# A change to a kernel

A Trainium2 kernel in raw Bass. Each change is traced through the code before it is run; then its result is given, and at the end why.

## The inputs

From the reference program:

~~~python
kernel_name = 'mk_adaln_d1_jaxref_r8_c0a7a7'
~~~

The reference program's inputs, by name, type and shape:

~~~text
L0_attn_qkv: float32 [4, 512, 256]
L0_attn_in_proj: float32 [768, 256]
L0_attn_in_proj_bias: float32 [768]
L0_attn_out_w: float32 [256, 256]
L0_attn_out_b: float32 [256]
L0_attn_alibi_slopes: float32 [16]
L0_ffn_gate_w: float32 [8, 256]
L0_ffn_w1: float32 [704, 256]
L0_ffn_w3: float32 [704, 256]
L0_ffn_w2: float32 [256, 704]
L0_ffn_a1: float32 [8, 16, 256]
L0_ffn_b1: float32 [8, 704, 16]
L0_ffn_a3: float32 [8, 16, 256]
L0_ffn_b3: float32 [8, 704, 16]
L0_ffn_a2: float32 [8, 16, 704]
L0_ffn_b2: float32 [8, 256, 16]
L0_c: float32 [4, 256]
L0_wmod: float32 [256, 1536]
~~~

## The kernel

This version passes the check below. Parts that the changes do not touch are left out, as marked.

~~~python
from contextlib import ExitStack
import concourse.bass as bass
from concourse import mybir
P = 128
ALU = mybir.AluOpType
ACT = mybir.ActivationFunctionType
BF16 = mybir.dt.bfloat16
F32 = mybir.dt.float32
U32 = mybir.dt.uint32
LN_EPS = 1e-5
GATE_FLOOR = 0.25
PROB_FLOOR = 1e-10
LORA_SCALE = 2.0
MASKED = -3e38
LN_SLOPE = 0.6931471805599453 / 2 ** 23
LN_AT_ZERO = (127 - 0.043) * 0.6931471805599453
def adaln_block(nc, x, wqkvT, bqk, bv, woT, bo, slopes, gateT, w13T, w2T, a13T, b13T, a2T, b2T, cT, wmod,
                consts, pos_rows, out):
    B, S, D = x.shape
    H = slopes.shape[0]
    DH = D // H
    F = w2T.shape[0]
    E = gateT.shape[1]
    KT = D // P
    NB = S // P
    G = 4
    NG = H // G
    NF = F // P
    FT = F - NF * P
    NFT = NF + 1
    NQK = 2 * KT
    SCALE = float(DH) ** -0.5
    assert (B, S, D, H, F, E) == (4, 512, 256, 16, 704, 8) and FT == 64 and b13T.shape[0] == P
    R_SLOPE = 6 * DH
    R_POS = R_SLOPE + 3
    R_NORM = R_SLOPE + 6
    R_ALL = R_SLOPE + 9
    Q_PART = (0, 0, 1, 0, 1, 2)
    K_PART = (0, 1, 0, 2, 1, 0)
    WIDTH1, WIDTH2 = (128, 256, 384, 512), (512, 384, 256, 128)
    START2 = (0, 512, 1024, 896)
    COLS = 1280
    def pair_units(kind, p):
        h = 2 * p
        if kind == "p1":
            return [[(h, 3, 0)], [(h, 2, 0), (h, 0, 384)], [(h + 1, 3, 0)], [(h + 1, 2, 0), (h + 1, 0, 384)], [(h, 1, 0), (h + 1, 1, 256)]]
        return [[(h, 2, 0), (h + 1, 2, 256)], [(h, 0, 0)], [(h, 1, 0), (h, 3, 384)], [(h + 1, 0, 0)], [(h + 1, 1, 0), (h + 1, 3, 384)]]
    PAIRS, LEAD = H // 2, 4
    UNITS = 5
    units = []
    for p in range(PAIRS + LEAD):
        p2 = [("p2", (p - LEAD) * UNITS + i, u) for i, u in enumerate(pair_units("p2", p - LEAD))] if p >= LEAD else []
        p1 = [("p1", p * UNITS + i, u) for i, u in enumerate(pair_units("p1", p))] if p < PAIRS else []
# ... lines 54 to 57 left out
    place = {(kind, i): n for n, (kind, i, _) in enumerate(units)}
    NS = 2 * NFT
    HS = S // 2
    def attention_steps(engine, alone):
        late = {"act": {"p1": 2.1 if alone else 1.1, "p2": 0.4}, "dve": {"p1": 0.5}}.get(engine, {})
        floor_late, sum_late, norm_late = (3.6, 5.9, 8.2) if alone else (2.6, 3.9, 4.8)
        steps = []
        if alone and engine in ("pe", "act", "dve"):
            steps += [(5.3, "gates", 0)] if engine != "dve" else []
            steps += [] if engine == "pe" else [(len(units) + (2.1 if engine == "act" else 1.9), "statistics", 0)]
        for n, (kind, i, parts) in enumerate(units):
            if engine in ("pe", "act") or kind == "p1":
                steps.append((n + late.get(kind, 0), kind, (n, i, parts)))
        for p in range(PAIRS):
            end1, end2 = place["p1", UNITS * p + 4], place["p2", UNITS * p + 4]
            if engine == "dve":
# ... lines 74 to 85 left out
        return steps
    def ffn_steps(engine, alone):
        steps = []
        own = engine == "pe"
# ... lines 90 to 106 left out
    FIRST_BASE, STEP = (-9, -6, 1.1), 8.2
    def merged(engine, attention, ffn):
        return sorted((attention_steps(engine, not ffn) if attention else []) + (ffn_steps(engine, not attention) if ffn else []),
                      key=lambda step: step[0])
    def ring(ffn):
        return (0, 1, 2) if ffn else (0, 1, 2, 4, 5)
    with ExitStack() as ctx:
        def sb(name, shape, dt=F32):
            return ctx.enter_context(nc.sbuf_tensor(name, shape, dt))
        ps = ctx.enter_context(nc.psum_tensor("ps", [P, 8, 512], F32))
        ATT_BANK, FFN_BANK, T_BANK, OUT_BANK = 3, 4, 6, 7
        scratch = nc.dram_tensor("qk_scratch", (NQK * P, 3, S), BF16, kind="Internal").ap()
# ... lines 119 to 122 left out
        wqkv = sb("wqkv", [P, KT, 3 * D])
# ... lines 124 to 129 left out
        b_qk, b_v, b_o = sb("b_qk", [P, NQK]), sb("b_v", [P, D]), sb("b_o", [P, D])
        c_t, c_silu = sb("c_t", [P, KT, B]), sb("c_silu", [P, KT, B])
        mod_t = sb("mod_t", [P, 4, KT, B])
        gates = sb("gates", [P, B, 2, D])
# ... lines 134 to 137 left out
        mv1, rstd1 = sb("mv1", [P, B * NB, 2]), sb("rstd1", [P, B * NB])
# ... lines 139 to 141 left out
        xhat1, xhat2 = sb("xhat1", [P, NB, D]), sb("xhat2", [P, NB, D])
        modc = sb("modc", [P, 2, 2, KT])
        hT, h2T = sb("hT", [P, KT, S]), sb("h2T", [P, KT, S])
        QA, KA = sb("QA", [P, H, S], BF16), sb("KA", [P, H, S], BF16)
# ... lines 146 to 151 left out
        NPROB = 6
# ... lines 153 to 157 left out
        qk_p = early[:, 0:NQK * 3 * S // 2].bitcast(BF16).rearrange("p (t c n) -> p t c n", t=NQK, c=3)
        qk_f = early[:, 3072:3072 + 2 * S].rearrange("p (t n) -> p t n", t=2)
        qk_r = early[:, 4096:4096 + S]
# ... lines 161 to 170 left out
        select = route[0:B, 3072:3072 + B * P].rearrange("p (b n) -> p b n", b=B)
        g_abs, g_sgn, g_all = [route[0:B, c:c + 2 * D] for c in (3584, 4096, 4608)]
        sil, gw, tm = sb("sil", [P, 2, HS]), sb("gw", [P, 2, HS]), sb("tm", [P, 2, HS])
        act1, act2, gsum = sb("act1", [P, 2, HS]), sb("act2", [P, 2, HS]), sb("gsum", [P, 2, HS])
        per = dict(
            gbias_ready=1, x_biased=NB,
            ln1_now=2, ln1_xhat=NB, h1T_ps=KT, h1T_ready=KT,
            ln2_stat=NB, ln2_aggr=NB, ln2_veps=1, ln2_bits=1, ln2_log=1, ln2_seed=1, ln2_poly=8, ln2_xhat=NB, h2T_ps=KT, h2T_ready=KT,
            mod1_now=1, mod2_now=1, qk_ps=NQK, qk_evac=NQK, qk_hi=NQK, qk_res=NQK, qk_mid=NQK, qk_parts=NQK, v_ps=NB, v_ready=NB,
            vsuf_mid=1, vsuf_ready=1, q_out=16, k_out=16, rows_landed=16 * 12,
            p1_ps=UNITS * PAIRS, p1_max=UNITS * PAIRS, p1_done=UNITS * PAIRS, zbits_ready=NG, log_ready=NG, lse_first=NG, zinv_ready=NG,
            log_poly=6 * NG, lse_ready=NG, lse_hi=NG, lse_res=NG, lse_mid=NG, lse_parts=NG,
            lse_ps=NG, lse_evac=NG, lse_landed=48 * NG, p2_ps=UNITS * PAIRS, p2_exp=UNITS * PAIRS, p2_ready=H, pv_ps=NG, att_ready=NG,
            y_ps=NB, y_gated=NB, x1_ready=NB,
            logit_ps=1, logit_ready=1, top_ready=NB, topi_ready=NB, topf_ready=1, rdiff_ready=1, rexp_ready=1,
            rsum_ready=1, rw_ready=1, pick_ready=3, pick_ps=3, pickT_ready=4, pickd_ready=1, pickw_ready=2, u_ps=2, um_ready=4,
# ... lines 187 to 191 left out
                        f"{first}_seed": 1, f"{first}_poly": 8})
        once = """const_in x_in x_rest_in c_in wmod_in wmod_rest_in wqkv_in small_in rows_in out_w_in zero_done ffn_in cs_ready select_ready
            mod_ps mod_evac modt_ready gate_ps gate_abs gate_sgn gate_neg gate_floor gate_rows gate_wide gates_ready sl_1 sl_2 sl_3 sl_4 sl_5
            slope_wide bq_scaled const_ready""".split()
        s = {n: ctx.enter_context(nc.semaphore(n)) for n in [*per, *once]}
        block = ctx.enter_context(nc.Block())
        def wait(eng, name, b, k):
            eng.wait_ge(s[name], b * per[name] + k)
        def wait_apart(eng, name, b, k):
            value = b * per[name] + k
            if not isinstance(b, int):
                value = eng.to_reg(value)
            eng.wait_ge(s["const_ready"], 2)
            eng.wait_ge(s[name], value)
        def tile_cols(f):
            return (f * 2 * P, P) if f < NF else (NF * 2 * P, FT)
        def of_step(n):
            f, half = n % NFT, n // NFT
            return f, slice(half * HS, (half + 1) * HS), FFN_BANK + n % 2, n % 2, P if f < NF else FT
        @block.sync
        def _(sp):
            def load(dst, src, name):
                sp.dma_start(dst, src).then_inc(s[name], 16)
            xv = x.rearrange("b (i p) d -> p (b i) d", p=P)
            load(xs[:, 0:NB, :], xv[:, 0:NB, :], "x_in")
# ... lines 217 to 228 left out
            load(xs[:, NB:, :], xv[:, NB:, :], "x_rest_in")
            sp.wait_ge(s["slope_wide"], 6)
            for i in range(3):
                load(QA[R_SLOPE + i:R_SLOPE + i + 1, :, :], slope_w[:, i, :], "rows_in")
                load(KA[R_POS + i:R_POS + i + 1, :, :], slope_w[:, 3 + i, :], "rows_in")
            def regroup(b):
                for side, name in ((0, "q_out"), (1, "k_out")):
                    wait(sp, "qk_parts", b, (side + 1) * KT)
                    sp.dma_start(scratch[side * D:(side + 1) * D].rearrange("(t p) c q -> p t c q", p=P),
                                 qk_p[:, side * KT:(side + 1) * KT, :, :]).then_inc(s[name], 16)
                for side, name, dst, parts in ((0, "q_out", QA, Q_PART), (1, "k_out", KA, K_PART)):
                    wait(sp, name, b, 16)
                    src = scratch[side * D:(side + 1) * D].rearrange("(h d) c q -> d h c q", d=DH)
                    for r, part in enumerate(parts):
                        sp.dma_start(dst[r * DH:(r + 1) * DH, :, :], src[:, :, part, :]).then_inc(s["rows_landed"], 16)
            def run(ba, bf):
                for _, kind, n in merged("sp", ba is not None, bf is not None):
                    if kind == "norm_t":
                        wait(sp, "lse_evac", ba, n + 1)
                        for i in range(3):
                            sp.dma_start(QA[R_NORM + i:R_NORM + i + 1, n * G:(n + 1) * G, :],
                                         lse_t[i * G * NB:(i + 1) * G * NB, :]).then_inc(s["lse_landed"], 16)
                    elif kind == "result":
                        for i in (2 * n, 2 * n + 1):
                            wait(sp, "o_ready", bf, i + 1)
                            sp.dma_start(out[bf, i * P:(i + 1) * P, :], xs[:, bf * NB + i, :]).then_inc(s["store_done"], 16)
            regroup(0)
            run(0, None)
# ... lines 257 to 259 left out
            run(None, B - 1)
            sp.wait_ge(s["store_done"], B * per["store_done"])
        @block.gpsimd
        def _(pool):
            def load(dst, src, name):
                pool.dma_start(dst, src).then_inc(s[name], 16)
            wmod_v = wmod.rearrange("(k p) n -> p k n", p=P)
            load(wmod_s[:, :, 0:2 * D], wmod_v[:, :, 0:2 * D], "wmod_in")
# ... lines 268 to 286 left out
            def front(b):
                wait(pool, "v_ready", b, NB)
                nc.gpsimd.tensor_tensor(Vsuf[:, 1], V[:, 2], V[:, 3], ALU.add).then_inc(s["vsuf_mid"], 1)
                wait(pool, "vsuf_mid", b, 1)
                nc.gpsimd.tensor_tensor(Vsuf[:, 0], V[:, 1], Vsuf[:, 1], ALU.add).then_inc(s["vsuf_ready"], 1)
            def bias_of_y(b):
                nc.gpsimd.tensor_tensor(gbias, gates[:, b, 0, :], b_o[:], ALU.mult).then_inc(s["gbias_ready"], 1)
                wait(pool, "gbias_ready", b, 1)
                for i in range(NB):
                    nc.gpsimd.tensor_tensor(xs[:, b * NB + i, :], xs[:, b * NB + i, :], gbias, ALU.add).then_inc(s["x_biased"], 1)
            def routing(b):
                wait(pool, "pickT_ready", b, 2)
                nc.gpsimd.tensor_tensor(pickw[:, 2, :], pickT[:, 1, :], pickT[:, 0, :], ALU.subtract).then_inc(s["pickd_ready"], 1)
                wait(pool, "pickT_ready", b, 4)
                for k in range(2):
                    nc.gpsimd.tensor_tensor(pickw[:, k, :], pickT[:, k, :], pickT[:, 2 + k, :], ALU.mult).then_inc(s["pickw_ready"], 1)
            def ffn(b):
                routing(b)
                for n in range(NS):
                    f, cols, _, turn, m = of_step(n)
                    wait(pool, "fa_act", b, n + 1)
                    if n >= 1:
                        wait(pool, "gsum_ready", b, n)
                    nc.gpsimd.tensor_tensor(gw[0:m, 0, :], act1[0:m, turn, :], pickT[0:m, 2, cols], ALU.mult).then_inc(s["gw_ready"], 1)
                    wait(pool, "fb_act", b, n + 1)
                    nc.gpsimd.tensor_tensor(gw[0:m, 1, :], act2[0:m, turn, :], pickT[0:m, 3, cols], ALU.mult).then_inc(s["gw_ready"], 1)
                    wait(pool, "gw_ready", b, 2 * n + 2)
                    nc.gpsimd.tensor_tensor(gsum[0:m, turn, :], gw[0:m, 0, :], gw[0:m, 1, :], ALU.add).then_inc(s["gsum_ready"], 1)
            front(0)
            pool.wait_ge(s["gates_ready"], B)
            bias_of_y(0)
            with pool.Fori(0, B - 1) as b:
# ... lines 319 to 323 left out
        def _(act):
            def seed(tag, b, cols):
                wait(act, f"{tag}_log", b, 1)
                nc.scalar.activation(rstd0[:, 0:cols], logv[:, 0:cols], ACT.Exp, scale=-0.5).then_inc(s[f"{tag}_seed"], 1)
            def modulate(b, n, dst, bank):
                wait(act, f"mod{n}_now", b, 1)
                for k in range(KT):
                    wait(act, f"h{n}T_ps", b, k + 1)
                    nc.scalar.activation(dst[:, k, :], ps[:, bank + k, :], ACT.Identity, scale=modc[:, n - 1, 1, k:k + 1],
                                         bias=modc[:, n - 1, 0, k:k + 1]).then_inc(s[f"h{n}T_ready"], 1)
            def evacuate_qk(b, t):
                wait(act, "qk_ps", b, t + 1)
                if t >= 2:
                    wait(act, "qk_res", b, t - 1)
                nc.scalar.activation(qk_f[:, t % 2, :], ps[:, (t + 2) % 4, :], ACT.Identity, bias=b_qk[:, t:t + 1],
                                     scale=SCALE if t < KT else 1.0).then_inc(s["qk_evac"], 1)
            def routing(b):
                wait(act, "rdiff_ready", b, 1)
                nc.scalar.activation(rexp[:], rdiff[:], ACT.Exp).then_inc(s["rexp_ready"], 1)
                for k in range(3):
                    bank = (5, 3, 5)[k]
                    wait(act, "pick_ps", b, k + 1)
                    nc.scalar.copy(pickT[:, k, :], ps[:, bank, :]).then_inc(s["pickT_ready"], 1)
                nc.scalar.activation(pickT[:, 3, :], ps[:, 5, :], ACT.Identity, scale=-1.0, bias=half_c[:]).then_inc(s["pickT_ready"], 1)
            def run(ba, bf):
                banks = ring(bf is not None)
                for _, kind, n in merged("act", ba is not None, bf is not None):
                    if kind == "p1":
                        at, i, parts = n
                        wait(act, "p1_max", ba, i + 1)
                        for h, blk, c in parts:
                            scores = ps[:, banks[at % len(banks)], c:c + WIDTH1[blk]]
                            last = nc.scalar.activation(scores, scores, ACT.Exp, scale=-1.0, bias=shift[:, h, blk:blk + 1],
                                                        accum_out=zsum[:, h, blk:blk + 1])
                        last.then_inc(s["p1_done"], 1)
                    elif kind == "gates":
                        for b in range(B):
                            act.wait_ge(s["gate_wide"], b + 1)
                            nc.scalar.copy(gates[:, b].rearrange("p a d -> p (a d)"), ps[:, 6 + b % 2, :]).then_inc(s["gates_ready"], 1)
                    elif kind == "statistics":
                        seed("ln1b", 0, (B - 1) * NB)
                    elif kind == "norm":
                        wait(act, "log_ready", ba, n + 1)
                        nc.scalar.activation(zinv[:], logz[:], ACT.Exp, scale=-1.0).then_inc(s["zinv_ready"], 1)
                    elif kind == "norm_t":
                        wait(act, "lse_ps", ba, n + 1)
                        if n >= 1:
                            wait(act, "lse_landed", ba, 48 * n)
                        nc.scalar.copy(lse_t[:], ps[:, ATT_BANK, :].bitcast(BF16)[0:3 * G * NB, 0:P]).then_inc(s["lse_evac"], 1)
                    elif kind == "p2":
                        at, i, parts = n
                        p, u = i // UNITS, i % UNITS
                        slot = 2 * p % NPROB
                        wait(act, "p2_ps", ba, i + 1)
                        if 2 * p >= NPROB:
                            wait(act, "pv_ps", ba, (2 * p - NPROB) // G + 1)
                        if u:
                            v = u - 1
                            nc.scalar.activation(prob[:, slot + v // 2, (v % 2) * 512:(v % 2 + 1) * 512], ps[:, banks[at % len(banks)], :],
                                                 ACT.Exp).then_inc(s["p2_exp"], 1)
                        else:
                            nc.scalar.activation(prob[:, slot:slot + 2, 1024:1280], ps[:, banks[at % len(banks)], :].rearrange("p (h n) -> p h n", h=2),
                                                 ACT.Exp).then_inc(s["p2_exp"], 1)
                    elif kind == "pv":
                        wait(act, "pv_ps", ba, n + 1)
                        nc.scalar.copy(att[:, n, :], ps[:, ATT_BANK, :]).then_inc(s["att_ready"], 1)
                    elif kind in ("first", "second"):
                        f, cols, bank, turn, m = of_step(n)
                        slot, x_ = (0, "fa") if kind == "first" else (1, "fb")
                        wait(act, x_ + "_ps", bf, n + 1)
                        if n >= 1:
                            wait(act, x_ + "_act", bf, n)
                        nc.scalar.activation(sil[0:m, slot, :], ps[0:m, bank, 0:HS], ACT.Tanh, scale=0.5).then_inc(s[x_ + "_tanh"], 1)
            act.wait_ge(s["c_in"], 16)
            nc.scalar.activation(c_silu[:], c_t[:], ACT.Silu).then_inc(s["cs_ready"], 1)
            seed("ln1a", 0, NB)
            modulate(0, 1, hT, 0)
            for t in range(NQK):
                evacuate_qk(0, t)
            run(0, None)
            with act.Fori(0, B - 1) as b:
                modulate(b + 1, 1, hT, 0)
                seed("ln2", b, NB)
                for t in range(NQK):
                    evacuate_qk(b + 1, t)
                modulate(b, 2, h2T, FFN_BANK)
                routing(b)
                run(b + 1, b)
            seed("ln2", B - 1, NB)
            modulate(B - 1, 2, h2T, FFN_BANK)
            routing(B - 1)
            run(None, B - 1)
        @block.vector
        def _(dve):
            def row_stats(tag, b, first, count, mv, rstd):
                v, bits, lg, r0, a, e = [t_[:, 0:count] for t_ in (veps, vbits, logv, rstd0, ra, re)]
                for i in range(count):
                    nc.vector.bn_stats(stats[:, i, :], xs[:, first + i, :]).then_inc(s[f"{tag}_stat"], 1)
                for i in range(count):
                    wait_apart(dve, f"{tag}_stat", b, i + 1)
                    nc.vector.bn_aggr(mv[:, i, :], stats[:, i, :]).then_inc(s[f"{tag}_aggr"], 1)
                wait(dve, f"{tag}_aggr", b, count)
                nc.vector.tensor_scalar(v, mv[:, :, 1], LN_EPS, None, ALU.add).then_inc(s[f"{tag}_veps"], 1)
                wait(dve, f"{tag}_veps", b, 1)
                nc.vector.tensor_copy(bits, v.bitcast(U32)).then_inc(s[f"{tag}_bits"], 1)
                wait(dve, f"{tag}_bits", b, 1)
                nc.vector.tensor_scalar(lg, bits, LN_SLOPE, -LN_AT_ZERO, ALU.mult, ALU.add).then_inc(s[f"{tag}_log"], 1)
                poly = f"{tag}_poly"
                wait(dve, f"{tag}_seed", b, 1)
                nc.vector.tensor_tensor(a, r0, r0, ALU.mult).then_inc(s[poly], 1)
                wait(dve, poly, b, 1)
                nc.vector.tensor_tensor(a, a, v, ALU.mult).then_inc(s[poly], 1)
                wait(dve, poly, b, 2)
                nc.vector.tensor_scalar(e, a, -1.0, 1.0, ALU.mult, ALU.add).then_inc(s[poly], 1)
                wait(dve, poly, b, 3)
                nc.vector.tensor_scalar(a, e, 35 / 128, 5 / 16, ALU.mult, ALU.add).then_inc(s[poly], 1)
                wait(dve, poly, b, 4)
                nc.vector.tensor_tensor(a, a, e, ALU.mult).then_inc(s[poly], 1)
                wait(dve, poly, b, 5)
                nc.vector.scalar_tensor_tensor(out=a, in0=a, scalar=3 / 8, in1=e, op0=ALU.add, op1=ALU.mult).then_inc(s[poly], 1)
                wait(dve, poly, b, 6)
                nc.vector.scalar_tensor_tensor(out=a, in0=a, scalar=1 / 2, in1=e, op0=ALU.add, op1=ALU.mult).then_inc(s[poly], 1)
                wait(dve, poly, b, 7)
                nc.vector.scalar_tensor_tensor(out=rstd[:, 0:count], in0=a, scalar=1.0, in1=r0, op0=ALU.add, op1=ALU.mult).then_inc(s[poly], 1)
                wait(dve, poly, b, 8)
            def normalise(b, n, xhat, mv, rstd):
                for i in range(NB):
                    nc.vector.tensor_scalar(xhat[:, i, :], xs[:, b * NB + i, :], mv[:, i, 0:1], rstd[:, i:i + 1],
                                            ALU.subtract, ALU.mult).then_inc(s[f"ln{n}_xhat"], 1)
            def mod_of(b, n):
                nc.vector.tensor_copy(modc[:, n - 1].rearrange("p a k -> p (a k)"),
                                      mod_t[:, 2 * n - 2:2 * n].rearrange("p a k b -> p (a k) b")[:, :, b]).then_inc(s[f"mod{n}_now"], 1)
            def split_qk(b, t):
                wait(dve, "qk_evac", b, t + 1)
                nc.vector.tensor_copy(qk_p[:, t, 0, :], qk_f[:, t % 2, :]).then_inc(s["qk_hi"], 1)
                wait(dve, "qk_hi", b, t + 1)
                nc.vector.tensor_tensor(qk_r, qk_f[:, t % 2, :], qk_p[:, t, 0, :], ALU.subtract).then_inc(s["qk_res"], 1)
                wait(dve, "qk_res", b, t + 1)
                nc.vector.tensor_copy(qk_p[:, t, 1, :], qk_r).then_inc(s["qk_mid"], 1)
                wait(dve, "qk_mid", b, t + 1)
                nc.vector.tensor_tensor(qk_p[:, t, 2, :], qk_r, qk_p[:, t, 1, :], ALU.subtract).then_inc(s["qk_parts"], 1)
            def evacuate_v(b):
                for i in range(NB):
                    wait(dve, "v_ps", b, i // 2 * 2 + 2)
                    nc.vector.tensor_tensor(V[:, i, :, 0:DH], ps[:, 2 + i // 2, (i % 2) * D:(i % 2 + 1) * D].rearrange("p (h d) -> p h d", h=H),
                                            b_v[:].rearrange("p (h d) -> p h d", h=H), ALU.add).then_inc(s["v_ready"], 1)
            def routing(b):
                wait(dve, "logit_ps", b, 1)
                nc.vector.tensor_copy(logit[:].rearrange("p i e -> p (i e)"), ps[:, 5, 0:NB * E]).then_inc(s["logit_ready"], 1)
                wait_apart(dve, "logit_ready", b, 1)
                for i in range(NB):
                    nc.vector.max(top[:, i, :], logit[:, i, :]).then_inc(s["top_ready"], 1)
                for i in range(NB):
                    wait_apart(dve, "top_ready", b, i + 1)
                    nc.vector.max_index(top_i[:, i, :], top[:, i, :], logit[:, i, :]).then_inc(s["topi_ready"], 1)
                nc.vector.tensor_tensor(rdiff[:], top[:, :, 1], top[:, :, 0], ALU.subtract).then_inc(s["rdiff_ready"], 1)
                wait(dve, "topi_ready", b, NB)
                nc.vector.tensor_copy(top_f[:], top_i[:, :, 0:2]).then_inc(s["topf_ready"], 1)
                wait(dve, "topf_ready", b, 1)
                for k in range(2):
                    for i in range(NB):
                        last = nc.vector.tensor_scalar(pick[:, k, i, :], ecol, top_f[:, i, k:k + 1], LORA_SCALE, ALU.is_equal, ALU.mult)
                    last.then_inc(s["pick_ready"], 1)
                wait(dve, "rexp_ready", b, 1)
                nc.vector.tensor_scalar(rsum[:], rexp[:], 1.0, 2.0, ALU.add, ALU.mult).then_inc(s["rsum_ready"], 1)
                wait(dve, "rsum_ready", b, 1)
                nc.vector.reciprocal(rw[:], rsum[:]).then_inc(s["rw_ready"], 1)
                wait(dve, "rw_ready", b, 1)
                for i in range(NB):
                    last = nc.vector.tensor_scalar(pick[:, 2, i, :], ecol, 0.0, rw[:, i:i + 1], ALU.mult, ALU.add)
                last.then_inc(s["pick_ready"], 1)
                wait(dve, "u_ps", b, 2)
                wait(dve, "pickT_ready", b, 1)
                for k in range(2):
                    nc.vector.tensor_tensor(um[:, k, :], ps[:, 6 + k, :], pickT[:, 0, :], ALU.mult).then_inc(s["um_ready"], 1)
                wait(dve, "pickd_ready", b, 1)
                for k in range(2):
                    nc.vector.tensor_tensor(um[:, 2 + k, :], ps[:, 6 + k, :], pickw[:, 2, :], ALU.mult).then_inc(s["um_ready"], 1)
            def run(ba, bf):
                banks = ring(bf is not None)
                for _, kind, n in merged("dve", ba is not None, bf is not None):
# ... lines 505 to 512 left out
                    elif kind == "norm":
                        z = zsum[:, G * n:G * (n + 1), :].rearrange("p h i -> p (h i)")
                        wait(dve, "p1_done", ba, 2 * UNITS * (n + 1))
                        nc.vector.tensor_copy(zbits[:], z.bitcast(U32)).then_inc(s["zbits_ready"], 1)
                        wait(dve, "zbits_ready", ba, n + 1)
# ... lines 518 to 545 left out
                    elif kind == "floor":
                        slot = n % NPROB
                        wait(dve, "p2_exp", ba, UNITS * (n // 2) + 3 + 2 * (n % 2))
                        nc.vector.tensor_scalar(prob[:, slot, :], prob[:, slot, :], PROB_FLOOR, None, ALU.max).then_inc(s["p2_ready"], 1)
                    elif kind == "statistics":
# ... lines 551 to 565 left out
                    elif kind in ("first", "second"):
# ... lines 567 to 575 left out
                        h3 = ps[:, bank, HS:2 * HS] if f < NF else ps[FT:2 * FT, bank, 0:HS]
                        nc.vector.tensor_tensor(dst[0:m, turn, :], h3, sil[m0:m0 + m, slot, :], ALU.mult).then_inc(s[x_ + "_act"], 1)
                    elif kind == "weigh":
                        cols = slice(n * HS, (n + 1) * HS)
# ... lines 580 to 592 left out
                            nc.vector.tensor_tensor(osb[:, i % 2, :], ps[:, OUT_BANK, (i % 2) * D:(i % 2 + 1) * D], gates[:, bf, 1, :],
                                                    ALU.mult).then_inc(s["o_gated"], 1)
                        for i in (2 * n, 2 * n + 1):
                            wait(dve, "o_gated", bf, i + 1)
                            nc.vector.tensor_tensor(xs[:, bf * NB + i, :], xs[:, bf * NB + i, :], osb[:, i % 2, :],
                                                    ALU.add).then_inc(s["o_ready"], 1)
            dve.wait_ge(s["small_in"], 80)
            nc.vector.tensor_copy(slope_p[:, 0:1], slope[:]).then_inc(s["sl_1"], 1)
            dve.wait_ge(s["sl_1"], 1)
            nc.vector.tensor_tensor(slope_r[:, 0:1], slope[:], slope_p[:, 0:1], ALU.subtract).then_inc(s["sl_2"], 1)
            dve.wait_ge(s["sl_2"], 1)
            nc.vector.tensor_copy(slope_p[:, 1:2], slope_r[:, 0:1]).then_inc(s["sl_3"], 1)
            dve.wait_ge(s["sl_3"], 1)
            nc.vector.tensor_tensor(slope_p[:, 2:3], slope_r[:, 0:1], slope_p[:, 1:2], ALU.subtract).then_inc(s["sl_4"], 1)
            dve.wait_ge(s["sl_4"], 1)
            dve.wait_ge(s["const_in"], 16)
            for i in range(3):
                for sign in (1.0, -1.0):
                    nc.vector.tensor_scalar(slope_w[:, i if sign > 0 else 3 + i, :], slope_p[:, i:i + 1].to_broadcast([H, S]),
                                            sign, None, ALU.mult).then_inc(s["slope_wide"], 1)
            nc.vector.tensor_scalar(b_qk[:, 0:KT], b_qk[:, 0:KT], SCALE, None, ALU.mult).then_inc(s["bq_scaled"], 1)
            nc.vector.tensor_copy(ident_b[:], ident).then_inc(s["const_ready"], 1)
            nc.vector.tensor_copy(kmask_b[:], kmask).then_inc(s["const_ready"], 1)
            nc.vector.tensor_copy(select, const[0:B, 0:B].rearrange("p (b o) -> p b o", o=1).to_broadcast([B, B, P])).then_inc(s["select_ready"], 1)
            dve.wait_ge(s["x_in"], 16)
            dve.wait_ge(s["zero_done"], 6)
            dve.wait_ge(s["const_ready"], 2)
            dve.wait_ge(s["bq_scaled"], 1)
            row_stats("ln1a", 0, 0, NB, mv1[:, 0:NB], rstd1[:, 0:NB])
            normalise(0, 1, xhat1, mv1, rstd1)
            mods = ps[:, 4, 0:4 * KT * B].rearrange("p (a k b) -> p a k b", a=4, k=KT)
            for a in range(2):
                dve.wait_ge(s["mod_ps"], 1)
                nc.vector.tensor_scalar(mod_t[:, a], mods[:, a], float(a % 2), None, ALU.add).then_inc(s["modt_ready"], 1)
            dve.wait_ge(s["modt_ready"], 2)
            mod_of(0, 1)
            for t in range(NQK):
                split_qk(0, t)
            evacuate_v(0)
            for a in (2, 3):
                dve.wait_ge(s["mod_ps"], 2)
                nc.vector.tensor_scalar(mod_t[:, a], mods[:, a], float(a % 2), None, ALU.add).then_inc(s["modt_ready"], 1)
            dve.wait_ge(s["gate_ps"], 1)
            g = ps[0:B, 5, :]
# ... lines 637 to 642 left out
            dve.wait_ge(s["gate_floor"], 1)
            nc.vector.scalar_tensor_tensor(out=g_all, in0=g_sgn, scalar=-1.0, in1=g_abs, op0=ALU.add, op1=ALU.mult).then_inc(s["gate_rows"], 1)
            dve.wait_ge(s["gate_rows"], 1)
            run(0, None)
            with dve.Fori(0, B - 1) as b:
                nc.vector.tensor_copy(mv_now[:], mv1[:, bass.ds((b + 1) * NB, NB), 0:1]).then_inc(s["ln1_now"], 1)
                nc.vector.tensor_copy(rstd_now[:], rstd1[:, bass.ds((b + 1) * NB, NB)]).then_inc(s["ln1_now"], 1)
                mod_of(b + 1, 1)
                wait(dve, "ln1_now", b, 2)
                normalise(b + 1, 1, xhat1, mv_now, rstd_now)
                row_stats("ln2", b, b * NB, NB, mv2, rstd2)
                normalise(b, 2, xhat2, mv2, rstd2)
                mod_of(b, 2)
                for t in range(NQK):
                    split_qk(b + 1, t)
                evacuate_v(b + 1)
                routing(b)
                run(b + 1, b)
            wait_apart(dve, "x1_ready", B - 1, NB)
            row_stats("ln2", B - 1, (B - 1) * NB, NB, mv2, rstd2)
            normalise(B - 1, 2, xhat2, mv2, rstd2)
# ... lines 664 to 667 left out
        def _(pe):
            mm = nc.tensor.matmul
            def transposes(b, n, xhat, bank):
                for k in range(KT):
                    for i in range(NB):
                        wait(pe, f"ln{n}_xhat", b, i + 1)
                        last = nc.tensor.transpose(ps[:, bank + k, i * P:(i + 1) * P], xhat[:, i, k * P:(k + 1) * P], ident)
                    last.then_inc(s[f"h{n}T_ps"], 1)
            def front(b):
                transposes(b, 1, xhat1, 0)
                wait(pe, "h1T_ready", b, KT)
                for t in range(NQK):
                    for k in range(KT):
                        last = mm(ps[:, (t + 2) % 4, :], wqkv[:, k, t * P:(t + 1) * P], hT[:, k, :], start=k == 0, stop=k == KT - 1)
                    last.then_inc(s["qk_ps"], 1)
                wait(pe, "qk_evac", b, 2)
                for i in range(NB):
                    for k in range(KT):
                        last = mm(ps[:, 2 + i // 2, (i % 2) * D:(i % 2 + 1) * D], hT[:, k, i * P:(i + 1) * P],
                                  wqkv[:, k, 2 * D:3 * D], start=k == 0, stop=k == KT - 1)
                    last.then_inc(s["v_ps"], 1)
            def targets(n):
                f, _, bank, _, _ = of_step(n)
                c0, _ = tile_cols(f)
                return [(ps[:, bank, 0:HS], c0), (ps[:, bank, HS:2 * HS], c0 + P)][:2 if f < NF else 1]
            def base(b, n, j):
                f, cols, bank, _, _ = of_step(n)
                if n == 1 and j == 0:
                    wait(pe, "pickT_ready", b, 4)
                if n >= 2 and j == 0:
                    wait(pe, "fb_act", b, n - 1)
                if j < len(targets(n)):
                    dst, c0 = targets(n)[j]
                    for k in range(KT):
                        mm(dst, w13[:, k, c0:c0 + P], h2T[:, k, cols], start=j == 0 and k == 0, stop=True, skip_group_check=True)
# ... lines 703 to 737 left out
            def run(ba, bf):
                banks = ring(bf is not None)
                norms, sums = 0, 0
                for _, kind, n in merged("pe", ba is not None, bf is not None):
                    if kind in ("p1", "p2"):
                        at, i, parts = n
                        if at == 0:
                            wait(pe, "rows_landed", ba, per["rows_landed"])
                            wait(pe, "v_ready", ba, NB)
                            wait(pe, "qk_evac", ba, NQK)
                        if at >= len(banks):
                            was, j, _ = units[at - len(banks)]
                            wait(pe, "p1_done" if was == "p1" else "p2_exp", ba, j + 1)
                    if kind == "p1":
                        for h, blk, c in parts:
                            last = mm(ps[:, banks[at % len(banks)], c:c + WIDTH1[blk]], QA[0:R_NORM, h, blk * P:(blk + 1) * P],
                                      KA[0:R_NORM, h, 0:WIDTH1[blk]], start=True, stop=True)
                        last.then_inc(s["p1_ps"], 1)
                    elif kind == "p2":
                        if i % (2 * UNITS) == 0:
                            wait(pe, "lse_landed", ba, 48 * (i // (2 * UNITS) + 1))
                        for h, blk, c in parts:
                            mm(ps[:, banks[at % len(banks)], c:c + P], ident_b[:], kmask_b[:], start=True, stop=True)
                            last = mm(ps[:, banks[at % len(banks)], c:c + WIDTH2[blk]], KA[0:R_ALL, h, blk * P:(blk + 1) * P], QA[0:R_ALL, h, blk * P:S],
                                      start=False, stop=True, skip_group_check=True)
                        last.then_inc(s["p2_ps"], 1)
                    elif kind == "gates":
                        for b in range(B):
                            if b >= 2:
                                pe.wait_ge(s["gates_ready"], b - 1)
                            mm(ps[:, 6 + b % 2, :], select[:, b, :], g_all, start=True, stop=True).then_inc(s["gate_wide"], 1)
                    elif kind == "norm_t":
                        wait_apart(pe, "lse_parts", ba, n + 1)
                        if norms:
                            wait(pe, "lse_evac", ba, norms)
                        if sums:
                            wait(pe, "att_ready", ba, sums)
# ... lines 775 to 777 left out
                    elif kind == "pv":
                        n, part = n
                        if part == 0:
# ... lines 781 to 784 left out
                            else:
                                wait(pe, "vsuf_ready", ba, 1)
                            sums += 1
                            for i in range(NB - 1):
# ... lines 789 to 801 left out
                    elif kind == "y":
                        if bf is None:
                            pe.wait_ge(s["out_w_in"], 64)
                        wait(pe, "att_ready", ba, NG)
                        wait(pe, "p2_exp", ba, UNITS * PAIRS)
                        for i in range(NB):
                            for g in range(NG):
# ... lines 809 to 832 left out
                        last.then_inc(s["down_ps"], 1)
                    elif kind == "result":
                        wait(pe, "tm_ready", bf, n + 1)
                        for i in range(2):
                            mm(ps[:, OUT_BANK, i * D:(i + 1) * D], tm[:, 0, i * P:(i + 1) * P], b2[:], start=False, stop=True,
                               skip_group_check=True).then_inc(s["o_ps"], 1)
            pe.wait_ge(s["const_ready"], 2)
            pe.wait_ge(s["wmod_in"], 16)
            pe.wait_ge(s["cs_ready"], 1)
            def modulation(a, chunk):
                for t in range(KT):
                    for k in range(KT):
                        last = mm(ps[:, 4, (a * KT + t) * B:(a * KT + t + 1) * B], wmod_s[:, k, chunk * D + t * P:chunk * D + (t + 1) * P],
                                  c_silu[:, k, :], start=k == 0, stop=k == KT - 1)
                return last
            modulation(0, 0)
            modulation(1, 1).then_inc(s["mod_ps"], 1)
            pe.wait_ge(s["wqkv_in"], 16)
            front(0)
            pe.wait_ge(s["wmod_rest_in"], 16)
            pe.wait_ge(s["modt_ready"], 2)
            modulation(2, 3)
            modulation(3, 4).then_inc(s["mod_ps"], 1)
            for n, chunk in enumerate((2, 5)):
                for k in range(KT):
                    last = mm(ps[0:B, 5, n * D:(n + 1) * D], c_silu[:, k, :], wmod_s[:, k, chunk * D:(chunk + 1) * D], start=k == 0, stop=k == KT - 1)
            last.then_inc(s["gate_ps"], 1)
            pe.wait_ge(s["rows_in"], 16 * 15)
            pe.wait_ge(s["select_ready"], 1)
            pe.wait_ge(s["modt_ready"], 4)
            pe.wait_ge(s["gate_rows"], 1)
            run(0, None)
            pe.wait_ge(s["ffn_in"], 128)
            pe.wait_ge(s["small_in"], 80)
            with pe.Fori(0, B - 1) as b:
                wait(pe, "y_gated", b, NB)
# ... lines 869 to 874 left out
_OUT = (4, 512, 256)
def kernel(L0_attn_qkv, L0_attn_in_proj, L0_attn_in_proj_bias, L0_attn_out_w, L0_attn_out_b, L0_attn_alibi_slopes, L0_ffn_gate_w,
# ... lines 877 to 885 left out
    E, R, D = a["a1"].shape
    F = a["w1"].shape[0]
    def pair(u, v):
        cuts = list(range(0, F, 128))
        return np.concatenate([m[:, n:n + 128] for n in cuts for m in (u, v)], axis=1)
    def ranks(w):
        return w.transpose(0, 2, 1).reshape(E * R, w.shape[1])
# ... lines 893 to 907 left out
    for name, v in arrays.items():
        v = np.ascontiguousarray(v)
        feed[f"in_{name}"] = v
        args.append(nc.dram_tensor(f"in_{name}", v.shape, mybir.dt.from_np(v.dtype), kind="ExternalInput").ap())
    args.append(nc.dram_tensor("result", _OUT, F32, kind="ExternalOutput").ap())
# ... lines 913 to 915 left out
~~~

## The check

Each version is built for the chip and then run in the instruction-level simulator with its race detector on. The run must end, and the outputs must be finite and agree with the reference within bounds. A version can fail by a data race, a semaphore race, a deadlock, NaN or inf, wrong values, a read of memory that it has not written, or a refusal by the build. The simulator fills memory that was never written with NaN and refuses most reads of bytes that still belong to an earlier tile.

## Change 1, to the kernel above

~~~diff
--- before.py
+++ after.py
@@ -63,8 +63,8 @@
         floor_late, sum_late, norm_late = (3.6, 5.9, 8.2) if alone else (2.6, 3.9, 4.8)
         steps = []
         if alone and engine in ("pe", "act", "dve"):
-            steps += [(5.3, "gates", 0)] if engine != "dve" else []
-            steps += [] if engine == "pe" else [(len(units) + (2.1 if engine == "act" else 1.9), "statistics", 0)]
+            steps += [] if engine == "dve" else [(20 + 4 * b + (1.5 if engine == "act" else 0), "gates", b) for b in range(B)]
+            steps += [] if engine == "pe" else [(len(units) + (4.9 if engine == "act" else 4.7), "statistics", 0)]
         for n, (kind, i, parts) in enumerate(units):
             if engine in ("pe", "act") or kind == "p1":
                 steps.append((n + late.get(kind, 0), kind, (n, i, parts)))
@@ -177,7 +177,7 @@
             ln1_now=2, ln1_xhat=NB, h1T_ps=KT, h1T_ready=KT,
             ln2_stat=NB, ln2_aggr=NB, ln2_veps=1, ln2_bits=1, ln2_log=1, ln2_seed=1, ln2_poly=8, ln2_xhat=NB, h2T_ps=KT, h2T_ready=KT,
             mod1_now=1, mod2_now=1, qk_ps=NQK, qk_evac=NQK, qk_hi=NQK, qk_res=NQK, qk_mid=NQK, qk_parts=NQK, v_ps=NB, v_ready=NB,
-            vsuf_mid=1, vsuf_ready=1, q_out=16, k_out=16, rows_landed=16 * 12,
+            vsuf_mid=1, vsuf_ready=1, parts_out=16 * NQK, rows_a_landed=16 * 12, rows_b_landed=16 * 12,
             p1_ps=UNITS * PAIRS, p1_max=UNITS * PAIRS, p1_done=UNITS * PAIRS, zbits_ready=NG, log_ready=NG, lse_first=NG, zinv_ready=NG,
             log_poly=6 * NG, lse_ready=NG, lse_hi=NG, lse_res=NG, lse_mid=NG, lse_parts=NG,
             lse_ps=NG, lse_evac=NG, lse_landed=48 * NG, p2_ps=UNITS * PAIRS, p2_exp=UNITS * PAIRS, p2_ready=H, pv_ps=NG, att_ready=NG,
@@ -195,12 +195,13 @@
             slope_wide bq_scaled const_ready""".split()
         s = {n: ctx.enter_context(nc.semaphore(n)) for n in [*per, *once]}
         block = ctx.enter_context(nc.Block())
+        QK_ORDER = (0, 2, 1, 3)
         def wait(eng, name, b, k):
             eng.wait_ge(s[name], b * per[name] + k)
         def wait_apart(eng, name, b, k):
-            value = b * per[name] + k
-            if not isinstance(b, int):
-                value = eng.to_reg(value)
+            if isinstance(b, int):
+                return wait(eng, name, b, k)
+            value = eng.to_reg(b * per[name] + k)
             eng.wait_ge(s["const_ready"], 2)
             eng.wait_ge(s[name], value)
         def tile_cols(f):
@@ -232,15 +233,19 @@
                 load(QA[R_SLOPE + i:R_SLOPE + i + 1, :, :], slope_w[:, i, :], "rows_in")
                 load(KA[R_POS + i:R_POS + i + 1, :, :], slope_w[:, 3 + i, :], "rows_in")
             def regroup(b):
-                for side, name in ((0, "q_out"), (1, "k_out")):
-                    wait(sp, "qk_parts", b, (side + 1) * KT)
-                    sp.dma_start(scratch[side * D:(side + 1) * D].rearrange("(t p) c q -> p t c q", p=P),
-                                 qk_p[:, side * KT:(side + 1) * KT, :, :]).then_inc(s[name], 16)
-                for side, name, dst, parts in ((0, "q_out", QA, Q_PART), (1, "k_out", KA, K_PART)):
-                    wait(sp, name, b, 16)
-                    src = scratch[side * D:(side + 1) * D].rearrange("(h d) c q -> d h c q", d=DH)
-                    for r, part in enumerate(parts):
-                        sp.dma_start(dst[r * DH:(r + 1) * DH, :, :], src[:, :, part, :]).then_inc(s["rows_landed"], 16)
+                for half in range(KT):
+                    wait(sp, "qk_parts", b, 2 * half + 2)
+                    for side in range(2):
+                        t = side * KT + half
+                        sp.dma_start(scratch[t * P:(t + 1) * P], qk_p[:, t, :, :]).then_inc(s["parts_out"], 16)
+                for half, landed in ((0, "rows_a_landed"), (1, "rows_b_landed")):
+                    wait(sp, "parts_out", b, 32 * KT if half else 32)
+                    heads = slice(half * H // 2, (half + 1) * H // 2)
+                    for side, dst, parts in ((0, QA, Q_PART), (1, KA, K_PART)):
+                        t = side * KT + half
+                        src = scratch[t * P:(t + 1) * P].rearrange("(h d) c q -> d h c q", d=DH)
+                        for r, part in enumerate(parts):
+                            sp.dma_start(dst[r * DH:(r + 1) * DH, heads, :], src[:, :, part, :]).then_inc(s[landed], 16)
             def run(ba, bf):
                 for _, kind, n in merged("sp", ba is not None, bf is not None):
                     if kind == "norm_t":
@@ -331,12 +336,15 @@
                     wait(act, f"h{n}T_ps", b, k + 1)
                     nc.scalar.activation(dst[:, k, :], ps[:, bank + k, :], ACT.Identity, scale=modc[:, n - 1, 1, k:k + 1],
                                          bias=modc[:, n - 1, 0, k:k + 1]).then_inc(s[f"h{n}T_ready"], 1)
-            def evacuate_qk(b, t):
-                wait(act, "qk_ps", b, t + 1)
-                if t >= 2:
-                    wait(act, "qk_res", b, t - 1)
-                nc.scalar.activation(qk_f[:, t % 2, :], ps[:, (t + 2) % 4, :], ACT.Identity, bias=b_qk[:, t:t + 1],
-                                     scale=SCALE if t < KT else 1.0).then_inc(s["qk_evac"], 1)
+            def evacuate_qk(b, n, t):
+                wait(act, "qk_ps", b, n + 1)
+                scale = SCALE if t < KT else 1.0
+                nc.scalar.activation(qk_p[:, t, 0, :], ps[:, (n + 2) % 4, :], ACT.Identity, bias=b_qk[:, t:t + 1],
+                                     scale=scale).then_inc(s["qk_hi"], 1)
+                if n >= 2:
+                    wait(act, "qk_res", b, n - 1)
+                nc.scalar.activation(qk_f[:, n % 2, :], ps[:, (n + 2) % 4, :], ACT.Identity, bias=b_qk[:, t:t + 1],
+                                     scale=scale).then_inc(s["qk_evac"], 1)
             def routing(b):
                 wait(act, "rdiff_ready", b, 1)
                 nc.scalar.activation(rexp[:], rdiff[:], ACT.Exp).then_inc(s["rexp_ready"], 1)
@@ -357,9 +365,8 @@
                                                         accum_out=zsum[:, h, blk:blk + 1])
                         last.then_inc(s["p1_done"], 1)
                     elif kind == "gates":
-                        for b in range(B):
-                            act.wait_ge(s["gate_wide"], b + 1)
-                            nc.scalar.copy(gates[:, b].rearrange("p a d -> p (a d)"), ps[:, 6 + b % 2, :]).then_inc(s["gates_ready"], 1)
+                        act.wait_ge(s["gate_wide"], n + 1)
+                        nc.scalar.copy(gates[:, n].rearrange("p a d -> p (a d)"), ps[:, 6 + n % 2, :]).then_inc(s["gates_ready"], 1)
                     elif kind == "statistics":
                         seed("ln1b", 0, (B - 1) * NB)
                     elif kind == "norm":
@@ -398,14 +405,15 @@
             nc.scalar.activation(c_silu[:], c_t[:], ACT.Silu).then_inc(s["cs_ready"], 1)
             seed("ln1a", 0, NB)
             modulate(0, 1, hT, 0)
-            for t in range(NQK):
-                evacuate_qk(0, t)
+            act.wait_ge(s["bq_scaled"], 1)
+            for n, t in enumerate(QK_ORDER):
+                evacuate_qk(0, n, t)
             run(0, None)
             with act.Fori(0, B - 1) as b:
                 modulate(b + 1, 1, hT, 0)
                 seed("ln2", b, NB)
-                for t in range(NQK):
-                    evacuate_qk(b + 1, t)
+                for n, t in enumerate(QK_ORDER):
+                    evacuate_qk(b + 1, n, t)
                 modulate(b, 2, h2T, FFN_BANK)
                 routing(b)
                 run(b + 1, b)
@@ -453,14 +461,15 @@
             def mod_of(b, n):
                 nc.vector.tensor_copy(modc[:, n - 1].rearrange("p a k -> p (a k)"),
                                       mod_t[:, 2 * n - 2:2 * n].rearrange("p a k b -> p (a k) b")[:, :, b]).then_inc(s[f"mod{n}_now"], 1)
-            def split_qk(b, t):
-                wait(dve, "qk_evac", b, t + 1)
-                nc.vector.tensor_copy(qk_p[:, t, 0, :], qk_f[:, t % 2, :]).then_inc(s["qk_hi"], 1)
-                wait(dve, "qk_hi", b, t + 1)
-                nc.vector.tensor_tensor(qk_r, qk_f[:, t % 2, :], qk_p[:, t, 0, :], ALU.subtract).then_inc(s["qk_res"], 1)
-                wait(dve, "qk_res", b, t + 1)
+            def split_qk(b, n, t):
+                wait(dve, "qk_evac", b, n + 1)
+                wait(dve, "qk_hi", b, n + 1)
+                if n:
+                    wait(dve, "qk_parts", b, n)
+                nc.vector.tensor_tensor(qk_r, qk_f[:, n % 2, :], qk_p[:, t, 0, :], ALU.subtract).then_inc(s["qk_res"], 1)
+                wait(dve, "qk_res", b, n + 1)
                 nc.vector.tensor_copy(qk_p[:, t, 1, :], qk_r).then_inc(s["qk_mid"], 1)
-                wait(dve, "qk_mid", b, t + 1)
+                wait(dve, "qk_mid", b, n + 1)
                 nc.vector.tensor_tensor(qk_p[:, t, 2, :], qk_r, qk_p[:, t, 1, :], ALU.subtract).then_inc(s["qk_parts"], 1)
             def evacuate_v(b):
                 for i in range(NB):
@@ -596,6 +605,9 @@
                             wait(dve, "o_gated", bf, i + 1)
                             nc.vector.tensor_tensor(xs[:, bf * NB + i, :], xs[:, bf * NB + i, :], osb[:, i % 2, :],
                                                     ALU.add).then_inc(s["o_ready"], 1)
+            dve.wait_ge(s["x_in"], 16)
+            row_stats("ln1a", 0, 0, NB, mv1[:, 0:NB], rstd1[:, 0:NB])
+            normalise(0, 1, xhat1, mv1, rstd1)
             dve.wait_ge(s["small_in"], 80)
             nc.vector.tensor_copy(slope_p[:, 0:1], slope[:]).then_inc(s["sl_1"], 1)
             dve.wait_ge(s["sl_1"], 1)
@@ -614,20 +626,15 @@
             nc.vector.tensor_copy(ident_b[:], ident).then_inc(s["const_ready"], 1)
             nc.vector.tensor_copy(kmask_b[:], kmask).then_inc(s["const_ready"], 1)
             nc.vector.tensor_copy(select, const[0:B, 0:B].rearrange("p (b o) -> p b o", o=1).to_broadcast([B, B, P])).then_inc(s["select_ready"], 1)
-            dve.wait_ge(s["x_in"], 16)
             dve.wait_ge(s["zero_done"], 6)
-            dve.wait_ge(s["const_ready"], 2)
-            dve.wait_ge(s["bq_scaled"], 1)
-            row_stats("ln1a", 0, 0, NB, mv1[:, 0:NB], rstd1[:, 0:NB])
-            normalise(0, 1, xhat1, mv1, rstd1)
             mods = ps[:, 4, 0:4 * KT * B].rearrange("p (a k b) -> p a k b", a=4, k=KT)
             for a in range(2):
                 dve.wait_ge(s["mod_ps"], 1)
                 nc.vector.tensor_scalar(mod_t[:, a], mods[:, a], float(a % 2), None, ALU.add).then_inc(s["modt_ready"], 1)
             dve.wait_ge(s["modt_ready"], 2)
             mod_of(0, 1)
-            for t in range(NQK):
-                split_qk(0, t)
+            for n, t in enumerate(QK_ORDER):
+                split_qk(0, n, t)
             evacuate_v(0)
             for a in (2, 3):
                 dve.wait_ge(s["mod_ps"], 2)
@@ -653,8 +660,8 @@
                 row_stats("ln2", b, b * NB, NB, mv2, rstd2)
                 normalise(b, 2, xhat2, mv2, rstd2)
                 mod_of(b, 2)
-                for t in range(NQK):
-                    split_qk(b + 1, t)
+                for n, t in enumerate(QK_ORDER):
+                    split_qk(b + 1, n, t)
                 evacuate_v(b + 1)
                 routing(b)
                 run(b + 1, b)
@@ -676,9 +683,9 @@
             def front(b):
                 transposes(b, 1, xhat1, 0)
                 wait(pe, "h1T_ready", b, KT)
-                for t in range(NQK):
+                for n, t in enumerate(QK_ORDER):
                     for k in range(KT):
-                        last = mm(ps[:, (t + 2) % 4, :], wqkv[:, k, t * P:(t + 1) * P], hT[:, k, :], start=k == 0, stop=k == KT - 1)
+                        last = mm(ps[:, (n + 2) % 4, :], wqkv[:, k, t * P:(t + 1) * P], hT[:, k, :], start=k == 0, stop=k == KT - 1)
                     last.then_inc(s["qk_ps"], 1)
                 wait(pe, "qk_evac", b, 2)
                 for i in range(NB):
@@ -742,9 +749,11 @@
                     if kind in ("p1", "p2"):
                         at, i, parts = n
                         if at == 0:
-                            wait(pe, "rows_landed", ba, per["rows_landed"])
+                            wait(pe, "rows_a_landed", ba, per["rows_a_landed"])
                             wait(pe, "v_ready", ba, NB)
                             wait(pe, "qk_evac", ba, NQK)
+                        if at == place["p1", UNITS * PAIRS // 2]:
+                            wait(pe, "rows_b_landed", ba, per["rows_b_landed"])
                         if at >= len(banks):
                             was, j, _ = units[at - len(banks)]
                             wait(pe, "p1_done" if was == "p1" else "p2_exp", ba, j + 1)
@@ -762,10 +771,9 @@
                                       start=False, stop=True, skip_group_check=True)
                         last.then_inc(s["p2_ps"], 1)
                     elif kind == "gates":
-                        for b in range(B):
-                            if b >= 2:
-                                pe.wait_ge(s["gates_ready"], b - 1)
-                            mm(ps[:, 6 + b % 2, :], select[:, b, :], g_all, start=True, stop=True).then_inc(s["gate_wide"], 1)
+                        if n >= 2:
+                            pe.wait_ge(s["gates_ready"], n - 1)
+                        mm(ps[:, 6 + n % 2, :], select[:, n, :], g_all, start=True, stop=True).then_inc(s["gate_wide"], 1)
                     elif kind == "norm_t":
                         wait_apart(pe, "lse_parts", ba, n + 1)
                         if norms:
@@ -836,7 +844,6 @@
                         for i in range(2):
                             mm(ps[:, OUT_BANK, i * D:(i + 1) * D], tm[:, 0, i * P:(i + 1) * P], b2[:], start=False, stop=True,
                                skip_group_check=True).then_inc(s["o_ps"], 1)
-            pe.wait_ge(s["const_ready"], 2)
             pe.wait_ge(s["wmod_in"], 16)
             pe.wait_ge(s["cs_ready"], 1)
             def modulation(a, chunk):
@@ -848,6 +855,7 @@
             modulation(0, 0)
             modulation(1, 1).then_inc(s["mod_ps"], 1)
             pe.wait_ge(s["wqkv_in"], 16)
+            pe.wait_ge(s["const_in"], 16)
             front(0)
             pe.wait_ge(s["wmod_rest_in"], 16)
             pe.wait_ge(s["modt_ready"], 2)
@@ -859,6 +867,7 @@
             last.then_inc(s["gate_ps"], 1)
             pe.wait_ge(s["rows_in"], 16 * 15)
             pe.wait_ge(s["select_ready"], 1)
+            pe.wait_ge(s["const_ready"], 2)
             pe.wait_ge(s["modt_ready"], 4)
             pe.wait_ge(s["gate_rows"], 1)
             run(0, None)
~~~

### Trace

1. The hunks, in order.
- attention_steps: "gates" becomes four steps at 20+4b (ACT +1.5); "statistics" moves to len(units)+4.9 / +4.7. PSUM banks 6 and 7, `gates`, `gate_wide`, `gates_ready`.
- `per`: `q_out`, `k_out`, `rows_landed` become `parts_out=16 * NQK`, `rows_a_landed`, `rows_b_landed`.
- `QK_ORDER = (0, 2, 1, 3)`; `wait_apart` with an int `b` drops the `const_ready` wait.
- SP `regroup`: four scratch stores, then 24 gathers into QA and KA by halves of heads.
- ACT `evacuate_qk`: writes `qk_p[:, t, 0, :]` and then `qk_f`, with an added `bq_scaled` wait.
- ACT gates: one copy per step.
- DVE `split_qk`: loses the hi copy and gains a `qk_parts` wait.
- DVE prologue: `row_stats("ln1a")` and `normalise` move to the front.
- PE: front order, row waits, gates per step, `const_in` in place of the first `const_ready` wait.

2. Gates. PE steps lie at 20, 24, 28, 32 and ACT steps at 21.5, 25.5, 29.5, 33.5. For n=0 and 1 the banks are 6 and 7. For n=2, PE waits `gates_ready` >= 1, so the copy of n=0 has left bank 6. For n=3 it waits for 2, which frees bank 7. ACT waits `gate_wide` >= n+1. The ring in this run is (0, 1, 2, 4, 5) and attention uses bank 3, so banks 6 and 7 are free of scores. The producers of `g_all` and `select` are waited for by `gate_rows` and `select_ready` before `run(0, None)`. The steps that might reuse `route` are partly left out.

3. Statistics. DVE enters `row_stats` at 84.7 and waits for the seed; ACT gives the seed at 84.9, after `wait(act, "ln1b_log", 0, 1)`. With 40 p1 and 40 p2 units, len(units) is 80 and the last ACT p2 lies near 79.4. The placement of "y" and "pv" is in the left-out part of attention_steps, so nothing is concluded from it.

4. `wait_apart` with an int. Does any use depend on the dropped `const_ready` wait? The PE norm_t use in `run(0, None)` reads constants, but PE keeps `pe.wait_ge(s["const_ready"], 2)` just before that run. The DVE uses with int `b` need only their own statistic. Inside Fori the register form remains. Closed.

5. DVE prologue. `bn_stats` reads xs after `dve.wait_ge(s["x_in"], 16)`, whose load covers `xs[:, 0:NB, :]`. `seed("ln1a")` on ACT waits for the log. `zero_done` is no longer ahead of the statistics; the buffers that `row_stats` uses are written by its own chain. PE transposes use `ident`, and `const_in` >= 16 now stands before `front(0)`. The wait on `const_ready` for `ident_b` and `kmask_b` stands before `run(0, None)`. The pieces fit.

6. ACT bias. `b_qk` columns 0 and 1 are scaled in place by DVE with `bq_scaled` as the increment, and ACT waits for it. Columns 2 and 3 come from the small loads; DVE waited `small_in` >= 80 before that instruction, so ACT inherits it. Ordered.

7. evacuate and split, with (n, t) = (0,0), (1,2), (2,1), (3,3). Banks (n+2)%4 are 2, 3, 0, 1 on PE and ACT alike. `qk_f` slot n%2: for n=2, ACT waits `qk_res` >= 1, so the read of slot 0 by n=0 is done; for n=3 it waits for 2. DVE waits both `qk_evac` and `qk_hi` >= n+1. `qk_r` is rewritten at n only after `qk_parts` >= n, which follows the last reader. ACT writes bf16 to SBUF from PSUM; the Trainium skill (ScalarE) gives strict FIFO, and the V matmuls into banks 2 and 3 wait `qk_evac` >= 2, which is incremented by the second read. The residual is the fp32 value less its own bf16 rounding, as before. Closed.

8. `regroup` stores, b=0. half=0 waits `qk_parts` >= 2, which means t=0 and t=2 are complete, and issues stores D1 (t=0) and D2 (t=2). half=1 waits for 4 and issues D3 (t=1) and D4 (t=3). Each store has `.then_inc(s["parts_out"], 16)`. The sources match QK_ORDER, and the store of tile t covers 128 scratch rows, which are 8 heads of 16.

9. `regroup` gathers. For half=0, `wait(sp, "parts_out", b, 32 * KT if half else 32)` is a wait for 32. Does 32 mean that D1 and D2 landed? The wait is in the second loop, after all four stores are issued. Between D2 and D3 stands only `qk_parts` >= 4, which DVE satisfies without regard to any store. So up to 64 increments from four DMAs can be in flight, and 32 can come from, say, 16 of D3 plus 16 of D1, or a mixture of partial counts.

10. Does the SP queue order close that? The Trainium skill (DMA: Bandwidth & Descriptors) says completion is not FIFO per issuing engine, that two DMAs through one engine are not ordered, and that two DMAs in flight sharing a semaphore let an early threshold be filled by the later one's engine completions; it advises one semaphore per in-flight slot. Each [128, ...] store sprays over up to 16 engines that finish independently. No wait in the printed code holds D3 until `parts_out` is 32. In the old code `q_out` and `k_out` each had a single DMA per wait, so the threshold could be met in one way only. The suspicion stands.

11. Consequence. The first gathers read `scratch[0:128]` and `scratch[256:384]`, written by D1 and D2, under a wait that D3 and D4 can meet. The semaphore itself is ambiguous, and the scratch read that follows has no proven order. For half=1 the wait is 64, the full total, and it is sound.

12. Other waits on DMA counts. `rows_a_landed` 12*16=192 is waited for in full, `rows_b_landed` likewise, each with its own semaphore. `place["p1", 20]` is the first unit of pair 4, head 8, which is the first head of the second half; p2 units before it in the order take heads 0 and 1. Closed. For b+1, `qk_p` is rewritten after PE passed both row waits in the previous run, so the stores have been read out.

13. Weighing. The gates, split and prologue changes hold on the printed lines. The wait of 32 on `parts_out`, met by increments of four unordered stores, arises at the first `regroup(0)`, on the first pass through SP. It is a matter of the semaphore before it is one of the scratch bytes. The forecast is a semaphore race at that wait; a data race on `scratch` is the next possible form of the same fault.

Verdict before the run: it fails with a semaphore race (chance of passing: 10 in 100).

### Result

The version failed with a semaphore race.

~~~text
SemaphoreRace: SP (I-85) waits for semaphore $128 parts_out >= 32, which can be met by SP (I-79) (incremented it to 16), SP (I-80) (incremented it to 32) and also by SP (I-82) (incremented it to 48), SP (I-83) (incremented it to 64): on hardware the wait may pass after either.
~~~

## Trying a fix

Step 9 found this fault: I-79 and I-80 are the half=0 stores, I-82 and I-83 the half=1 stores, and I-85 is the wait for `parts_out` >= 32. The first gathers need a threshold that all four stores must fill: 64.

~~~diff
--- before.py
+++ after.py
@@ -239,6 +239,6 @@
                         t = side * KT + half
                         sp.dma_start(scratch[t * P:(t + 1) * P], qk_p[:, t, :, :]).then_inc(s["parts_out"], 16)
+                wait(sp, "parts_out", b, 32 * KT)
                 for half, landed in ((0, "rows_a_landed"), (1, "rows_b_landed")):
-                    wait(sp, "parts_out", b, 32 * KT if half else 32)
                     heads = slice(half * H // 2, (half + 1) * H // 2)
                     for side, dst, parts in ((0, QA, Q_PART), (1, KA, K_PART)):
~~~

Four stores add 64 per batch, exactly 32 * KT, and the next batch's stores come after this wait, so it can be met in only one way. The gathers of the first half still go first and keep their own semaphore, and `rows_a_landed` now also implies that every read of `qk_p` has ended. No semaphore is added. The remaining risk is a second fault that the first hid, likely in left-out reuse of `early`, where ACT now writes `qk_p`. Chance of passing: 77 in 100.

The patched version passed the check.

The pass confirms that a wait for the full 64 leaves the simulator no race; the patched version was not run on a chip. The patch cures the fault but adds more order than needed: the first-half gathers now wait for the second-half stores too, an overlap given up. "The first gathers need a threshold" of 64 is too strong: with 32 waited for before the half=1 stores are issued, 32 would do.

## Why change 1 failed

The message reports a wait that either pair of stores can meet. The rule behind it, for DMA increments on one semaphore: an increment that a wait did not count must be ordered after the wait or after the increments it counted. The half=1 stores were ordered after neither. The Trainium skill's DMA page agrees: completion is not FIFO per issuing engine.

A chip could be harmed: the half-0 gathers could read `scratch` rows that have not landed (not run). The original had one store each on `q_out` and `k_out`.

The trace in hindsight. Steps 9 and 10 decided it, and they hold.

Step 4 is false in "The DVE uses with int `b` need only their own statistic": `wait_apart(dve, "x1_ready", B - 1, NB)` also has an int `b` and waits for `x1_ready`. Its closing stands: `const_ready` counts the copies into `ident_b` and `kmask_b`, which DVE never reads, and PE waits for it before `run(0, None)`.

Step 7 takes strict FIFO from the wrong page: the pages on PSUM and TensorE state it, not the one on ScalarE. The order itself holds.

Step 6 rests on left-out loads for which semaphore brings `b_qk`. Step 12 rests on left-out lines for the order of units and for where PE calls `front(b+1)`.

The `scratch` data race of steps 11 and 13 is the same fault's memory side; the patched version lacks it. Its pass also settles, for the simulator, step 3's open placement of "statistics" and step 2's reuse of `route`.

To carry over. When a change splits DMAs into groups that share one semaphore, check, for every wait below the full total, that the later group's increments are ordered after that wait or after the increments that it counts; otherwise the later group can meet it.
